# A change to a kernel

A Trainium2 kernel in raw Bass. Each change is traced through the code before it is run; then its result is given, and at the end why.

## The inputs

From the reference program:

~~~python
kernel_name = 'mk_adaln_d1_jaxref_r8_bc00a9'
~~~

The reference program's inputs, by name, type and shape:

~~~text
L0_attn_hidden_states: float32 [8, 512, 128]
L0_attn_Wq: float32 [128, 128]
L0_attn_bq: float32 [128]
L0_attn_Wk: float32 [128, 128]
L0_attn_bk: float32 [128]
L0_attn_Wv: float32 [128, 128]
L0_attn_bv: float32 [128]
L0_attn_Wo: float32 [128, 128]
L0_attn_bo: float32 [128]
L0_attn_rel_emb: float32 [257, 8]
L0_attn_M: float32 [16, 8, 8]
L0_attn_z: float32 [16, 8]
L0_attn_gate_alpha: float32 []
L0_ffn_gate_w: float32 [32, 128]
L0_ffn_gate_bias: float32 [32]
L0_ffn_w_gate: float32 [32, 64, 128]
L0_ffn_w_up: float32 [32, 64, 128]
L0_ffn_w_down: float32 [32, 128, 64]
L0_ffn_sh_gate: float32 [128, 128]
L0_ffn_sh_up: float32 [128, 128]
L0_ffn_sh_down: float32 [128, 128]
L0_c: float32 [8, 128]
L0_wmod: float32 [128, 768]
~~~

## The kernel

This version passes the check below. Parts that the changes do not touch are left out, as marked.

~~~python
from contextlib import ExitStack
import numpy as np
import concourse.bass as bass
from concourse import mybir
F32 = mybir.dt.float32
BF16 = mybir.dt.bfloat16
F32R = mybir.dt.float32r
ALU = mybir.AluOpType
ACT = mybir.ActivationFunctionType
AX_X = mybir.AxisListType.X
P = 128
B, S, D = 8, 512, 128
H, HD = 16, 8
HP = H // 2
KB = S // P
QG = 32
NG = S // QG
# ... lines 18 to 22 left out
E, I, G = 32, 64, 8
TOPG, TOPK = 4, 8
BLK = E * I // P
# ... lines 26 to 38 stand in the diff
    ctx = ExitStack()
    with ctx:
        def sb(name, shape, dt=F32):
            return ctx.enter_context(nc.sbuf_tensor(name, shape, dt))
        def sem(name):
            return ctx.enter_context(nc.semaphore(name))
        ident = sb("ident", [P, P])
        identb = sb("identb", [P, P], BF16)
        wq, wk, wv, wo = (sb(n, [P, D]) for n in ("wq", "wk", "wv", "wo"))
# ... lines 48 to 61 left out
        w_router = sb("w_router", [P, E])
        b_router = sb("b_router", [P, E])
        wg_hi, wg_lo, wu_hi, wu_lo = (
            sb(n, [P, BLK + 1, P], F32R) for n in ("wg_hi", "wg_lo", "wu_hi", "wu_lo"))
        wd = sb("wd", [P, BLK + 1, P])
# ... lines 67 to 72 stand in the diff
        rstd = sb("rstd", [P, KB])
# ... lines 74 to 76 left out
        q_pc, k_pc, far_pc = (sb(n, [P, 3, S], BF16) for n in ("q_pc", "k_pc", "far_pc"))
# ... lines 78 to 84 stand in the diff
        content_op = sb("content_op", [P, 2, S], BF16)
        rel_op = sb("rel_op", [P, 2, S], BF16)
        copied = sb("copied", [P, NCOPY, KB, S], BF16)
        key_max = sb("key_max", [P, NCOPY, S], BF16)
        col_max = sb("col_max", [P, KB, NG], BF16)
        max_rows = sb("max_rows", [KB * NG, P], BF16)
# ... lines 91 to 94 left out
        qrel = sb("qrel", [P, H, S], BF16)
# ... lines 96 to 116 stand in the diff
        top1, top2 = sb("top1", [P, KB * G]), sb("top2", [P, KB * G])
# ... lines 118 to 130 left out
        combine_pc = sb("combine_pc", [P, KB, 3, E], BF16)
# ... lines 132 to 140 left out
        ps = ctx.enter_context(nc.psum_tensor("ps", [P, 8, 512], F32))
        bank = [ps[:, n, :] for n in range(8)]
# ... lines 143 to 153 left out
        x_in, var_done, rstd_done, h_done, h_turned, h_t_done = (
            sem(n) for n in ("x_in", "var_done", "rstd_done", "h_done", "h_turned", "h_t_done"))
# ... lines 156 to 160 left out
        neg_part_done, neg_exp_done, sigma_done, linear_mm, linear_halves = (
            sem(n) for n in ("neg_part_done", "neg_exp_done", "sigma_done", "linear_mm", "linear_halves"))
        prep_chain, out_chain = sem("prep_chain"), sem("out_chain")
        operands_a, scores_a, scores_copied, half_maxima, key_maxima = (
            sem(n) for n in ("operands_a", "scores_a", "scores_copied", "half_maxima", "key_maxima"))
        max_turned, group_maxima, col_max_turned, max_rows_done, max_in = (
            sem(n) for n in ("max_turned", "group_maxima", "col_max_turned", "max_rows_done", "max_in"))
        handed_over, scores_b, exps, pv_done = (sem(n) for n in ("handed_over", "scores_b", "exps", "pv_done"))
        res_in, ctx_copied_a, ctx_copied_v, ctx_turned = (
            sem(n) for n in ("res_in", "ctx_copied_a", "ctx_copied_v", "ctx_turned"))
        comb_done, comb_turned, comb_t_done, attn_mm, attn_t_done, attn_turned, residual_done = (
            sem(n) for n in ("comb_done", "comb_turned", "comb_t_done", "attn_mm", "attn_t_done", "attn_turned",
                             "residual_done"))
        var2_done, rstd2_done, h2_done, h2_turned, h2_t_done, h2_split = (
            sem(n) for n in ("var2_done", "rstd2_done", "h2_done", "h2_turned", "h2_t_done", "h2_split"))
        logits_done, sigmoid_done, combine_done, combine_turned, combine_t_done = (
            sem(n) for n in ("logits_done", "sigmoid_done", "combine_done", "combine_turned", "combine_t_done"))
# ... lines 178 to 183 stand in the diff
                   max_stored]
# ... lines 185 to 198 left out
        RUNS = [(0, 3, 0, 0), (3, 2, 1, 0), (5, 1, 2, 0)]
# ... lines 200 to 217 stand in the diff
        block = ctx.enter_context(nc.Block())
        @block.sync
        def _(sp):
            def load(pairs, done):
                for dst, src in pairs:
                    sp.dma_start(dst, src).then_inc(done, 16)
            def load_x(b):
                sp.dma_start(x_pre[:], a["x"][bass.ds(b, 1)].rearrange("o (n p) d -> p (o n) d", p=P)
                             ).then_inc(x_in, 16)
            def load_for_output(b):
                sp.wait_ge(pv_done, ONE + NU * (b + 1))
                sp.nop(nofuse=True)
                sp.dma_start(x_res, a["x"][bass.ds(b, 1)].rearrange("o (n p) d -> p (o n) d", p=P)).then_inc(res_in, 16)
# ... lines 231 to 249 left out
            def load_stacks(b):
                sp.wait_ge(pieces_stored, ONE + 16 * N_STORES * (b + 1))
                sp.nop(nofuse=True)
                sp.wait_ge(scores_b, ONE + KB * NG * b)
                for s in range(2):
                    for r, (pq, _) in enumerate(PIECES):
                        rows = slice(SLOT * s + HD * r, SLOT * s + HD * (r + 1))
                        sp.dma_start(qst[rows, :, s, :], q_dram[0, pq].rearrange("(d a s) q -> s d a q", d=HD, s=2)[s]
                                     ).then_inc(stacks_in, 16)
                    for r, n, pq, pk in RUNS:
                        rows = slice(SLOT * s + HD * r, SLOT * s + HD * (r + n))
                        for dst, keys in ((kst, k_dram[0]), (kst_far, k_dram[1])):
                            sp.dma_start(dst[rows], keys[pk:pk + n].rearrange("r (d a s) q -> s (r d) a q", d=HD, s=2)[s]
                                         ).then_inc(stacks_in, 16)
                        sp.dma_start(qrel[rows].rearrange("p h q -> p (h q)"),
                                     q_dram[1 + s, pq].rearrange("(d h) q -> d (h q)", d=HD).unsqueeze(0).broadcast_to(
                                         [n, HD, H * S])).then_inc(stacks_in, 16)
            def load_maxima(b):
                sp.wait_ge(max_in, ONE + 32 * b)
                sp.nop(nofuse=True)
                sp.wait_ge(max_rows_done, b + 1)
                for a2 in range(2):
                    for s in range(2):
                        sp.dma_start(max_dram[s].rearrange("(c a) g q -> a c g q", a=2)[a2],
                                     max_rows[:, (2 * a2 + s) * QG:(2 * a2 + s + 1) * QG]).then_inc(max_stored, 16)
                sp.wait_ge(max_stored, ONE + 64 * (b + 1))
                sp.nop(nofuse=True)
                for s in range(2):
                    sp.dma_start(qst[SLOT * s + MROW:SLOT * s + MROW + 1, :, s, :],
                                 max_dram[s:s + 1].rearrange("s a g q -> s a (g q)")).then_inc(max_in, 16)
# ... lines 280 to 286 stand in the diff
            load(table_loads, tables_in)
            load(expert_loads, experts_in)
            store_pieces(0)
            sp.wait_ge(pool_set, POOL_SETS)
# ... lines 291 to 306 stand in the diff
        def _(pool):
# ... lines 308 to 361 left out
        def _(act):
# ... lines 363 to 374 left out
            def bias_k(b):
                act.wait_ge(far_pieces_done, ONE + b)
                act.wait_ge(k_mm, b + 1)
                act.activation(k_t[:], bank[3], ACT.Identity, bias=bk[:]).then_inc(k_biased, 1)
            def copy_lead(b):
                act.wait_ge(q_pieces_done, b + 1)
                act.wait_ge(lead_stored, ONE + 16 * b)
                act.copy(q_lead[:], q_pc[:, 0, :].rearrange("p (j i) -> p i j", i=H)).then_inc(lead_copied, 1)
# ... lines 383 to 394 stand in the diff
                    if n % UNIT == 0:
                        act.wait_ge(pv_done, ONE + NU * b + max(u - 1, 0))
                    act.wait_ge(scores_b, ONE + KB * NG * b + n + 1)
                    q0 = QG * (g % UNIT)
                    act.activation(probs[:, u % 2, :, q0:q0 + QG], bank[n % NT].rearrange("p (h q) -> p h q", q=QG),
                                   ACT.Exp, scale=SCORE_SCALE).then_inc(exps, 1)
                    if prepare_next and n == TURN_H:
                        turned_h(b + 1)
                    if prepare_next and n == MM_Q:
                        bias_q(b + 1)
                    if prepare_next and n == MM_K:
                        bias_k(b + 1)
# ... lines 407 to 465 stand in the diff
            dve.wait_ge(vec_set, 1)
# ... lines 467 to 483 left out
            def cut_table():
                const_link(dve.tensor_copy(rel_piece, rel32))
                const_link(dve.tensor_scalar(rel[:], rel_piece, piece_mask[:, 0:1], None, ALU.mult))
                for piece in (1, 2):
# ... lines 488 to 490 left out
                    ins = dve.scalar_tensor_tensor(rel[:], rel_piece, piece_mask[:, piece:piece + 1], rel[:],
# ... lines 492 to 513 left out
                def link(ins):
                    nonlocal count
                    count += 1
                    ins.then_inc(prep_chain, 1)
                    dve.wait_ge(prep_chain, PREP_LINKS * b + count)
# ... lines 519 to 532 left out
                def split(src, pc, done):
                    link(dve.tensor_copy(pc[:, 0, :], src[:]))
                    link(dve.tensor_tensor(rest[:], src[:], pc[:, 0, :], ALU.subtract))
                    link(dve.tensor_copy(pc[:, 1, :], rest[:]))
                    dve.tensor_tensor(pc[:, 2, :], rest[:], pc[:, 1, :], ALU.subtract).then_inc(done, 1)
# ... lines 538 to 582 left out
            def group_halves(b, g):
# ... lines 584 to 586 left out
                if g >= NCOPY:
                    dve.wait_ge(max_turned, NG * b + g - NCOPY + 1)
                dve.wait_ge(half_maxima, NG * b + g + 1)
                dve.tensor_tensor(key_max[:, g % NCOPY, :], half[:, 0, :], half[:, 1, :], ALU.max).then_inc(key_maxima, 1)
            def group_reduce(b, g):
# ... lines 592 to 605 stand in the diff
                    count += 1
                    ins.then_inc(out_chain, 1)
                    dve.wait_ge(out_chain, OUT_LINKS * b + count)
                def combine_heads():
# ... lines 610 to 613 left out
                    link(dve.tensor_tensor(comb.rearrange("p n (h d) -> p (n h) d", d=HD), local[:, :, 0:HD],
                                           den_inv[:].unsqueeze(2).broadcast_to([P, KB * H, HD]), ALU.mult))
# ... lines 616 to 624 stand in the diff
                    dve.wait_ge(sigmoid_done, b + 1)
                    link(dve.tensor_tensor(biased[:], score[:], b_router[:].unsqueeze(1).broadcast_to([P, KB, E]),
# ... lines 627 to 659 left out
                def weigh_experts():
# ... lines 661 to 667 left out
                    link(dve.tensor_copy(combine_pc[:, :, 0, :], combine[:]))
                    link(dve.tensor_tensor(combine_rest[:], combine[:], combine_pc[:, :, 0, :], ALU.subtract))
# ... lines 670 to 688 stand in the diff
                    if maxima_next and h == DVE_AT["hand"]:
                        hand_over(b + 1)
                    if h == DVE_AT["residual"]:
                        residual()
                        variance(link, x1, var2_done)
# ... lines 694 to 732 stand in the diff
            hand_over(0)
            for k in range(1, NG + LAG):
                if k <= NG:
                    group_halves(0, k - 1)
                if k >= LAG:
# ... lines 738 to 747 stand in the diff
            for m in range(6):
                last = pe.matmul(ps[:, 0, B * m:B * (m + 1)], wmod[:, D * m:D * (m + 1)], silu_c, start=True, stop=True)
            last.then_inc(mod_mm, 1)
            def turn(dst, src, identity):
                for n in range(KB):
                    last = pe.transpose(dst(n), src(n), identity)
# ... lines 754 to 761 stand in the diff
                pe.matmul(bank[3], w[:], h_t[:], start=True, stop=True).then_inc(done, 1)
            def project_v(b):
                pe.wait_ge(k_biased, b + 1)
                for n in range(KB):
                    last = pe.matmul(cut(bank[3], n), cut(h_t, n), wv[:], start=True, stop=True)
                last.then_inc(v_mm, 1)
            def linear_half(b, half):
# ... lines 769 to 772 left out
                else:
                    pe.wait_ge(linear_halves, ONE + 2 * b + 1)
                for n in range(2):
# ... lines 776 to 788 stand in the diff
                    last = pe.matmul(dst, cut(keys[:, 0, :], kb), content_op[:, g % 2, :], start=True,
                                     stop=not near(kb, g), skip_group_check=True)
                    for u in range(2 if near(kb, g) else 0):
                        t0 = P * kb - (QG * g + H * u) + S - 1
                        last = pe.matmul(dst.rearrange("p (h q) -> p h q", q=QG)[:, :, H * u:H * (u + 1)],
                                         rel_lead[:, t0:t0 + P], rel_op[:, g % 2, 256 * u:256 * (u + 1)],
# ... lines 795 to 811 stand in the diff
                dst = bank[n % NT]
                if n >= NT:
                    pe.wait_ge(exps, ONE + KB * NG * b + n - NT + 1)
                keys = kst if near(kb, g) else kst_far
                for hp in range(HP):
                    last = pe.matmul(dst[:, 2 * QG * hp:2 * QG * (hp + 1)], cut(keys[:, hp, :], kb),
# ... lines 818 to 820 left out
                for j in range(0, QG if near(kb, g) else 0, 2):
                    q0 = QG * g + j
                    t0 = P * kb - q0 + S - 1
# ... lines 824 to 836 stand in the diff
                        last = pe.matmul(ps[32 * j:32 * (j + 1), 4 + c, QU * half:QU * (half + 1)],
                                         v_ones[:, kb, 4 * c + j, :], probs[:, u % 2, 4 * c + j, :],
                                         start=(u == 0), stop=(kb == KB - 1), tile_position=(0, 32 * j),
# ... lines 840 to 855 stand in the diff
                        project(b + 1, wk, q_biased, k_mm)
                    if prepare_next and n == MM_V:
                        project_v(b + 1)
                    if prepare_next and n == MM_LIN0:
# ... lines 860 to 879 stand in the diff
                        pe.wait_ge(ctx_copied_v, 2 * b + 2)
                        for n in range(KB):
                            for c in range(4):
                                last = pe.transpose(cut(bank[4 + n], c), cut(ctx_t[:, c, :], n), ident[:])
# ... lines 884 to 943 stand in the diff
# ... lines 944 to 948 left out
# ... lines 949 to 955 stand in the diff
            pe.wait_ge(consts_ready, 4)
# ... lines 957 to 967 stand in the diff
    by_dim = lambda w: np.asarray(w).reshape(H, HD, -1).transpose(1, 0, 2).reshape(D, -1)
# ... lines 969 to 986 left out
    down = np.asarray(v["L0_ffn_w_down"]).transpose(0, 2, 1).reshape(BLK, P, D)
    down = np.concatenate([down, t(v["L0_ffn_sh_down"])[None]], 0).transpose(1, 0, 2)
# ... lines 989 to 1003 left out
        "sel": np.tile(np.eye(E, dtype=f), (3, 1)),
# ... lines 1005 to 1019 left out
~~~

## The check

Each version is built for the chip and then run in the instruction-level simulator with its race detector on. The run must end, and the outputs must be finite and agree with the reference within bounds. A version can fail by a data race, a semaphore race, a deadlock, NaN or inf, wrong values, a read of memory that it has not written, or a refusal by the build. The simulator fills memory that was never written with NaN and refuses most reads of bytes that still belong to an earlier tile.

## Change 1, to the kernel above

~~~diff
--- before.py
+++ after.py
@@ -26,13 +26,15 @@
 BIG = 3.0e38
 SCORE_SCALE = float(1.0 / np.sqrt(np.float32(HD)))
 NT = 3
+NLEAD = 2
+TURN_BANK, TAIL_BANK = 2, 3
 UNIT = 8
 NU = KB * NG // UNIT
 QU = QG * UNIT
-NGATED = 6
+NGATED = 2
 NCOPY = 2
 ONE = 1
-PREP_LINKS, OUT_LINKS = 18, 27
+PREP_LINKS, OUT_LINKS = 18, 26
 def near(kb, g):
     return abs(kb - g * QG // P) <= 1
 def build(nc, a, out):
@@ -67,6 +69,7 @@
         sel32 = sb("sel32", [3 * E, E])
         sel = sb("sel", [3 * E, E, I], BF16)
         x_pre = sb("x_pre", [P, KB, D])
+        v_new = x_pre
         mod_pre = sb("mod_pre", [P, 2])
         stats = sb("stats", [P, KB, 6])
         mean_var = sb("mean_var", [P, KB, 2])
@@ -78,7 +81,6 @@
         q_even, q_odd = sb("q_even", [P, 3, S], BF16), sb("q_odd", [P, 3, S], BF16)
         q_lead = sb("q_lead", [P, H, 2 * NG], BF16)
         sigma = sb("sigma", [P, S])
-        v_new = sb("v_new", [P, KB, D])
         linear_new = sb("linear_new", [P, KB, D])
         linear_den = sb("linear_den", [P, KB, H])
         lead = sb("lead", [P, H, 2 * NG], BF16)
@@ -96,21 +98,21 @@
         probs = sb("probs", [P, 2, H, QU])
         spare = probs[:].rearrange("p a h q -> p (a h q)")
         ctx_t = spare[:, 0:4 * S].rearrange("p (a q) -> p a q", a=4)
+        comb_t, attn_t, h2_t = ctx_t[:, 0, :], ctx_t[:, 1, :], ctx_t[:, 3, :]
+        h2_nat = spare[:, 2 * S:3 * S].rearrange("p (n d) -> p n d", d=D)
         comb = spare[:, 4 * S:5 * S].rearrange("p (n d) -> p n d", d=D)
-        comb_t = spare[:, 5 * S:6 * S]
-        gated = spare[:, 0:NGATED * S].rearrange("p (a q) -> p a q", a=NGATED)
-        silu_g = spare[:, 6 * S:8 * S].rearrange("p (a q) -> p a q", a=2)
+        x_res = spare[:, 5 * S:6 * S].rearrange("p (n d) -> p n d", d=D)
+        gated = spare[:, 6 * S:8 * S].rearrange("p (a q) -> p a q", a=NGATED)
+        silu_g = spare[:, 8 * S:10 * S].rearrange("p (a q) -> p a q", a=2)
         inner = spare[:, 10 * S:12 * S].rearrange("p (a q) -> p a q", a=2)
-        attn_t, y_t = spare[:, 8 * S:9 * S], spare[:, 9 * S:10 * S]
-        h2_nat = spare[:, 12 * S:13 * S].rearrange("p (n d) -> p n d", d=D)
-        h2_t = spare[:, 13 * S:14 * S]
-        x_res = spare[:, 14 * S:15 * S].rearrange("p (n d) -> p n d", d=D)
-        combine_t = spare[0:3 * E, 15 * S:15 * S + S // 2].bitcast(BF16)
+        y_t = spare[:, 12 * S:13 * S]
         h2_hi, h2_lo = sb("h2_hi", [P, S], F32R), sb("h2_lo", [P, S], F32R)
         mod_post = sb("mod_post", [P, 5])
         linear = sb("linear", [P, KB, D])
         den_inv = sb("den_inv", [P, KB * H])
-        x1 = sb("x1", [P, KB, D])
+        x1, x_keep = sb("x1", [P, KB, D]), sb("x_keep", [P, KB, D])
+        mod_y = sb("mod_y", [P, 1])
+        combine_t = sb("combine_t", [3 * E, S], BF16)
         score = sb("score", [P, KB, E])
         biased = sb("biased", [P, KB, E])
         pair_hi, pair_lo = sb("pair_hi", [P, KB * G, 2]), sb("pair_lo", [P, KB * G, 2])
@@ -178,6 +180,7 @@
         gate_mm, up_mm, spread_mm, silu_done, gated_done, inner_done, down_mm = (
             sem(n) for n in ("gate_mm", "up_mm", "spread_mm", "silu_done", "gated_done", "inner_done", "down_mm"))
         y_t_done, y_turned, x2_done, stored = (sem(n) for n in ("y_t_done", "y_turned", "x2_done", "stored"))
+        kept, h2_rounded = sem("kept"), sem("h2_rounded")
         carried = [h_done, x2_done, q_copies_done, stacks_in, operands_a, scores_b, pieces_stored, scores_a,
                    col_max_turned, max_in, exps, pv_done, comb_done, sigma_done, h_turned, far_pieces_done,
                    stored, linear_halves, linear_mm, handed_over, lead_copied, lead_stored,
@@ -200,18 +203,12 @@
         N_STACK = 2 * (len(PIECES) + 3 * len(RUNS))
         N_MAX = 2
         TURN_H, MM_Q, MM_K, MM_V, EXP_NEG, MM_LIN0, MM_LIN1 = 18, 21, 26, 34, 37, 42, 48
-        PE_AT = dict(context=2, comb=6, attn=8, attn_turn=10, h2=15, route=18, weights=25)
-        ACT_AT = dict(comb=6, attn=8, h2=15, route=18, weights=26)
-        DVE_AT = dict(comb=4, hand=8, residual=10, norm=13, split=17, rank=19, choose=19, weigh=23)
-        GATES, WEIGHTS = 9, 12
-        SECOND_NORM = 7
-        SLOTS = GATES + BLK + 2
-        weighted_at = {k: [] for k in range(SLOTS)}
-        for n in range(BLK + 1):
-            k = max(WEIGHTS, GATES + n + 1)
-            while len(weighted_at[k]) == 2:
-                k += 1
-            weighted_at[k].append(n)
+        PE_AT = dict(context=1, comb=4, attn=5, attn_turn=7, h2=13, route=16)
+        ACT_AT = dict(comb=4, attn=5, h2=13, route=16)
+        DVE_AT = dict(comb=1, hand=3, residual=8, norm=10, rank=17, choose=20, weigh=23)
+        FIRST_BLOCK = 1
+        SECOND_NORM = 4
+        SLOTS = FIRST_BLOCK + BLK + 2
         VALUES = (1, 3, 5, 7)
         POOL_SETS, VEC_SETS = 6, 4
         LAG = 2
@@ -280,7 +277,7 @@
             def store_out(b):
                 sp.wait_ge(x2_done, ONE + b + 1)
                 sp.nop(nofuse=True)
-                sp.dma_start(out[bass.ds(b, 1)].rearrange("o (n p) d -> p (o n) d", p=P), x1[:]).then_inc(stored, 16)
+                sp.dma_start(out[bass.ds(b, 1)].rearrange("o (n p) d -> p (o n) d", p=P), x_keep[:]).then_inc(stored, 16)
             load(mod_loads, mod_in)
             load_x(0)
             load(first_loads, first_in)
@@ -291,16 +288,20 @@
             sp.wait_ge(vec_set, VEC_SETS)
             load_stacks(0)
             load_maxima(0)
-            with sp.Fori(0, B - 1) as t:
-                sp.wait_ge(h_turned, ONE + t + 1)
+            def one_batch(b):
+                sp.wait_ge(handed_over, ONE + 2 * b + 1)
                 sp.nop(nofuse=True)
-                load_x(t + 1)
-                store_pieces(t + 1)
-                load_for_output(t)
-                load_stacks(t + 1)
-                load_maxima(t + 1)
-                store_out(t)
+                load_x(b + 1)
+                store_pieces(b + 1)
+                load_for_output(b)
+                load_stacks(b + 1)
+                load_maxima(b + 1)
+            one_batch(0)
+            with sp.Fori(1, B - 1) as t:
+                one_batch(t)
+                store_out(t - 1)
             load_for_output(B - 1)
+            store_out(B - 2)
             store_out(B - 1)
             sp.wait_ge(stored, ONE + 16 * B)
         @block.gpsimd
@@ -383,12 +384,12 @@
             def exp_negative(b):
                 act.wait_ge(neg_part_done, b + 1)
                 act.activation(sigma[:], sigma[:], ACT.Exp).then_inc(neg_exp_done, 1)
-            def copy_scores(b, g):
-                if g >= NCOPY:
+            def copy_scores(b, g, tiles):
+                if g >= NCOPY and 0 in tiles:
                     act.wait_ge(key_maxima, NG * b + g - NCOPY + 1)
-                for kb in range(KB):
+                for kb in tiles:
                     act.wait_ge(scores_a, ONE + KB * NG * b + KB * g + kb + 1)
-                    act.copy(copied[:, g % NCOPY, kb, :], bank[(KB * g + kb) % NT]).then_inc(scores_copied, 1)
+                    act.copy(copied[:, g % NCOPY, kb, :], bank[(KB * g + kb) % NLEAD]).then_inc(scores_copied, 1)
             def attend(b, prepare_next):
                 for n in range(KB * NG):
                     kb, g, u = n // NG, n % NG, n // UNIT
@@ -407,59 +408,74 @@
                         copy_lead(b + 1)
                     if prepare_next and n == EXP_NEG:
                         exp_negative(b + 1)
-            def after_attend(b, maxima_next):
+            def gate_block(f, n):
+                act.wait_ge(gate_mm, (BLK + 1) * f + n + 1)
+                if n >= 2:
+                    act.wait_ge(gated_done, (BLK + 1) * f + n - 1)
+                act.activation(silu_g[:, n % 2, :], bank[4], ACT.Silu).then_inc(silu_done, 1)
+            def scale_output(f):
+                act.wait_ge(kept, 2 * f + 1)
+                act.wait_ge(down_mm, (BLK + 1) * (f + 1))
+                act.activation(y_t, bank[7], ACT.Identity, scale=mod_y[:, 0:1]).then_inc(y_t_done, 1)
+            def after_attend(b, feed, maxima_next):
                 act.wait_ge(pv_done, ONE + NU * (b + 1))
                 for c in range(2):
                     act.copy(ctx_t[:, c, :], bank[4 + c]).then_inc(ctx_copied_a, 1)
                 def steps(h):
                     if h == ACT_AT["comb"]:
                         act.wait_ge(comb_turned, b + 1)
-                        act.copy(comb_t, bank[4]).then_inc(comb_t_done, 1)
+                        act.copy(comb_t, bank[TAIL_BANK]).then_inc(comb_t_done, 1)
                     if h == ACT_AT["attn"]:
                         act.wait_ge(attn_mm, b + 1)
-                        act.activation(attn_t, bank[5], ACT.Identity, bias=mod_post[:, 4:5],
+                        act.activation(attn_t, bank[TAIL_BANK], ACT.Identity, bias=mod_post[:, 4:5],
                                        scale=mod_post[:, 0:1]).then_inc(attn_t_done, 1)
                     if h == ACT_AT["h2"]:
                         act.wait_ge(h2_turned, b + 1)
-                        act.activation(h2_t, bank[6], ACT.Identity, bias=mod_post[:, 1:2],
+                        act.activation(h2_t, bank[TAIL_BANK], ACT.Identity, bias=mod_post[:, 1:2],
                                        scale=mod_post[:, 2:3]).then_inc(h2_t_done, 1)
                     if h == ACT_AT["route"]:
                         act.wait_ge(logits_done, b + 1)
-                        act.activation(score[:], ps[:, 7, 0:KB * E].rearrange("p (n e) -> p n e", e=E),
+                        act.activation(score[:], ps[:, TAIL_BANK, 0:KB * E].rearrange("p (n e) -> p n e", e=E),
                                        ACT.Sigmoid).then_inc(sigmoid_done, 1)
-                    if h == ACT_AT["weights"]:
-                        act.wait_ge(combine_turned, b + 1)
-                        act.copy(combine_t, bank[6].bitcast(BF16)[0:3 * E, 0:S]).then_inc(combine_t_done, 1)
                 for k in range(SLOTS):
-                    steps(2 * k)
+                    n = k - FIRST_BLOCK
+                    steps(3 * k)
                     if maxima_next and k < NG:
-                        copy_scores(b + 1, k)
-                    steps(2 * k + 1)
-                    if GATES <= k <= GATES + BLK:
-                        n = k - GATES
-                        act.wait_ge(gate_mm, (BLK + 1) * b + n + 1)
-                        if n >= 2:
-                            act.wait_ge(gated_done, (BLK + 1) * b + n - 1)
-                        act.activation(silu_g[:, n % 2, :], bank[4], ACT.Silu).then_inc(silu_done, 1)
-                act.wait_ge(down_mm, (BLK + 1) * (b + 1))
-                act.activation(y_t, bank[7], ACT.Identity, scale=mod_post[:, 3:4]).then_inc(y_t_done, 1)
+                        copy_scores(b + 1, k, (0, 1))
+                    steps(3 * k + 1)
+                    if feed and 0 <= n <= BLK:
+                        gate_block(b - 1, n)
+                    if maxima_next and k < NG:
+                        copy_scores(b + 1, k, (2, 3))
+                    steps(3 * k + 2)
+                if feed:
+                    scale_output(b - 1)
+                act.wait_ge(combine_turned, b + 1)
+                act.copy(combine_t[:], bank[TAIL_BANK].bitcast(BF16)[0:3 * E, 0:S]).then_inc(combine_t_done, 1)
+            def feed_last(f):
+                for n in range(BLK + 1):
+                    gate_block(f, n)
+                scale_output(f)
             turned_h(0)
             bias_q(0)
             bias_k(0)
             copy_lead(0)
             exp_negative(0)
             for g in range(NG):
-                copy_scores(0, g)
+                copy_scores(0, g, range(KB))
             act.wait_ge(experts_in, 16 * len(expert_loads))
             act.copy(wg_hi[:], wg32).then_inc(experts_hi, 1)
             act.copy(wu_hi[:], wu32).then_inc(experts_hi, 1)
             act.wait_ge(tables_in, 16 * len(table_loads))
             act.copy(sel[:], sel32[:].unsqueeze(2).broadcast_to([3 * E, E, I])).then_inc(consts_ready, 1)
-            with act.Fori(0, B - 1) as t:
+            attend(0, True)
+            after_attend(0, False, True)
+            with act.Fori(1, B - 1) as t:
                 attend(t, True)
-                after_attend(t, True)
+                after_attend(t, True, True)
             attend(B - 1, False)
-            after_attend(B - 1, False)
+            after_attend(B - 1, True, False)
+            feed_last(B - 1)
         @block.vector
         def _(dve):
             dve.memset(v_ones[:], 0.0).then_inc(vec_set, 1)
@@ -592,14 +608,43 @@
                 if g == 0:
                     dve.wait_ge(col_max_turned, ONE + b)
                 dve.wait_ge(max_turned, NG * b + g + 1)
-                dve.tensor_reduce(col_max[:, :, g], bank[3].bitcast(BF16)[:, 0:KB * P].rearrange(
+                dve.tensor_reduce(col_max[:, :, g], bank[TURN_BANK].bitcast(BF16)[:, 0:KB * P].rearrange(
                     "p (c k) -> p c k", k=P), AX_X, ALU.max).then_inc(group_maxima, 1)
             def negate_maxima(b):
                 dve.wait_ge(max_stored, ONE + 64 * b)
                 dve.wait_ge(col_max_turned, ONE + b + 1)
-                dve.tensor_scalar(max_rows[:], bank[3].bitcast(BF16)[0:KB * NG, 0:P], -1.0, None,
+                dve.tensor_scalar(max_rows[:], bank[TURN_BANK].bitcast(BF16)[0:KB * NG, 0:P], -1.0, None,
                                   ALU.mult).then_inc(max_rows_done, 1)
-            def after_attend(b, maxima_next):
+            def gate_block(f, n):
+                e = (BLK + 1) * f + n
+                dve.wait_ge(silu_done, e + 1)
+                dve.wait_ge(up_mm, e + 1)
+                dve.tensor_tensor(gated[:, n % NGATED, :], bank[5], silu_g[:, n % 2, :],
+                                  ALU.mult).then_inc(gated_done, 1)
+            def weigh_block(f, n):
+                if n >= 2:
+                    dve.wait_ge(down_mm, (BLK + 1) * f + n - 1)
+                dve.wait_ge(gated_done, (BLK + 1) * f + n + 1)
+                dve.wait_ge(spread_mm, BLK * f + n + 1)
+                dve.tensor_tensor(inner[:, n % 2, :], bank[6], gated[:, n % NGATED, :],
+                                  ALU.mult).then_inc(inner_done, 1)
+            def add_output(f):
+                dve.wait_ge(kept, 2 * f + 2)
+                dve.wait_ge(y_turned, f + 1)
+                dve.tensor_tensor(x_keep[:], bank[6].rearrange("p (n d) -> p n d", d=D), x_keep[:],
+                                  ALU.add).then_inc(x2_done, 1)
+            def split(b, feed):
+                dve.wait_ge(h2_t_done, b + 1)
+                if feed:
+                    dve.wait_ge(up_mm, (BLK + 1) * b)
+                dve.tensor_copy(h2_hi[:], h2_t).then_inc(h2_rounded, 1)
+                dve.wait_ge(h2_rounded, b + 1)
+                dve.tensor_tensor(h2_lo[:], h2_t, h2_hi[:], ALU.subtract).then_inc(h2_split, 1)
+            def keep(f):
+                dve.wait_ge(stored, ONE + 16 * f)
+                dve.tensor_copy(mod_y[:], mod_post[:, 3:4]).then_inc(kept, 1)
+                dve.tensor_copy(x_keep[:], x1[:]).then_inc(kept, 1)
+            def after_attend(b, feed, maxima_next):
                 count = 0
                 def link(ins):
                     nonlocal count
@@ -616,9 +661,8 @@
                     dve.tensor_tensor(comb, comb, linear[:], ALU.add).then_inc(comb_done, 1)
                 def residual():
                     dve.wait_ge(res_in, 16 * (b + 1))
-                    dve.wait_ge(stored, ONE + 16 * b)
                     dve.wait_ge(attn_turned, b + 1)
-                    dve.tensor_tensor(x1[:], bank[5].rearrange("p (n d) -> p n d", d=D), x_res,
+                    dve.tensor_tensor(x1[:], bank[TAIL_BANK].rearrange("p (n d) -> p n d", d=D), x_res,
                                       ALU.add).then_inc(residual_done, 1)
                     dve.wait_ge(residual_done, b + 1)
                 def rank_groups():
@@ -670,19 +714,6 @@
                     link(dve.tensor_copy(combine_pc[:, :, 1, :], combine_rest[:]))
                     dve.tensor_tensor(combine_pc[:, :, 2, :], combine_rest[:], combine_pc[:, :, 1, :],
                                       ALU.subtract).then_inc(combine_done, 1)
-                def gate_block(n):
-                    e = (BLK + 1) * b + n
-                    dve.wait_ge(silu_done, e + 1)
-                    dve.wait_ge(up_mm, e + 1)
-                    dve.tensor_tensor(gated[:, n % NGATED, :], bank[5], silu_g[:, n % 2, :],
-                                      ALU.mult).then_inc(gated_done, 1)
-                def weigh_block(n):
-                    if n >= 2:
-                        dve.wait_ge(down_mm, (BLK + 1) * b + n - 1)
-                    dve.wait_ge(gated_done, (BLK + 1) * b + n + 1)
-                    dve.wait_ge(spread_mm, BLK * b + n + 1)
-                    dve.tensor_tensor(inner[:, n % 2, :], bank[6], gated[:, n % NGATED, :],
-                                      ALU.mult).then_inc(inner_done, 1)
                 def steps(h):
                     if h == DVE_AT["comb"]:
                         combine_heads()
@@ -694,39 +725,44 @@
                     if h == DVE_AT["norm"]:
                         dve.wait_ge(rstd2_done, b + 1)
                         normalise(x1, h2_nat, h2_done)
-                    if h == DVE_AT["split"]:
-                        dve.wait_ge(h2_t_done, b + 1)
-                        link(dve.tensor_copy(h2_hi[:], h2_t))
-                        dve.tensor_tensor(h2_lo[:], h2_t, h2_hi[:], ALU.subtract).then_inc(h2_split, 1)
                     if h == DVE_AT["rank"]:
                         rank_groups()
                     if h == DVE_AT["choose"]:
                         choose_experts()
                     if h == DVE_AT["weigh"]:
                         weigh_experts()
+                if feed:
+                    dve.wait_ge(kept, 2 * b)
                 batch_columns(mod_post, 2, 5, b)
                 dve.wait_ge(pv_done, ONE + NU * (b + 1))
                 for c in range(2, 4):
                     dve.tensor_copy(ctx_t[:, c, :], bank[4 + c]).then_inc(ctx_copied_v, 1)
                 for k in range(SLOTS):
-                    steps(2 * k)
+                    n = k - FIRST_BLOCK
+                    steps(3 * k)
                     if maxima_next and 1 <= k <= NG:
                         group_halves(b + 1, k - 1)
-                    steps(2 * k + 1)
+                    steps(3 * k + 1)
                     if maxima_next and LAG <= k < NG + LAG:
                         group_reduce(b + 1, k - LAG)
                     if maxima_next and k == NG + LAG:
                         negate_maxima(b + 1)
-                    if GATES <= k <= GATES + BLK:
-                        gate_block(k - GATES)
-                    for n in weighted_at[k]:
-                        if n < BLK:
-                            weigh_block(n)
-                dve.wait_ge(y_turned, b + 1)
-                dve.tensor_tensor(x1[:], bank[6].rearrange("p (n d) -> p n d", d=D), x1[:],
-                                  ALU.add).then_inc(x2_done, 1)
+                    if feed and 0 <= n <= BLK:
+                        gate_block(b - 1, n)
+                    steps(3 * k + 2)
+                    if feed and 0 <= n < BLK:
+                        weigh_block(b - 1, n)
+                split(b, feed)
+                if feed:
+                    add_output(b - 1)
                 if count != OUT_LINKS:
                     raise ValueError(f"OUT_LINKS is {count}")
+            def feed_last(f):
+                for n in range(BLK + 1):
+                    gate_block(f, n)
+                    if n < BLK:
+                        weigh_block(f, n)
+                add_output(f)
             prepare(0, first=True)
             dve.wait_ge(tables_in, 16 * len(table_loads))
             dve.tensor_copy(rel_lead[:], rel_lead32).then_inc(rel_lead_ready, 1)
@@ -738,10 +774,16 @@
                     group_reduce(0, k - LAG)
             negate_maxima(0)
             cut_table()
-            with dve.Fori(0, B - 1) as t:
+            prepare(1)
+            after_attend(0, False, True)
+            with dve.Fori(1, B - 1) as t:
+                keep(t - 1)
                 prepare(t + 1)
-                after_attend(t, True)
-            after_attend(B - 1, False)
+                after_attend(t, True, True)
+            keep(B - 2)
+            after_attend(B - 1, True, False)
+            keep(B - 1)
+            feed_last(B - 1)
         @block.tensor
         def _(pe):
             pe.wait_ge(silu_c_done, 1)
@@ -754,8 +796,11 @@
                 return last
             def cut(tile, n):
                 return tile[:, P * n:P * (n + 1)]
-            def turn_h(b):
+            def turn_h(b, after=None):
                 pe.wait_ge(h_done, ONE + b + 1)
+                if after is not None:
+                    pe.nop(nofuse=True)
+                    pe.wait_ge(combine_t_done, after)
                 turn(lambda n: cut(bank[3], n), lambda n: x_pre[:, n, :], ident[:]).then_inc(h_turned, 1)
             def project(b, w, before, done):
                 pe.wait_ge(before, b + 1)
@@ -776,13 +821,14 @@
                     last = pe.matmul(ps[:, 3, (D + H) * n:(D + H) * (n + 1)], cut(sigma, 2 * half + n), mz[:],
                                      start=True, stop=True)
                 last.then_inc(linear_mm, 1)
-            def lead_scores(b, g):
-                pe.wait_ge(operands_a, ONE + 2 * NG * b + 2 * g + 2)
-                for kb in range(KB):
+            def lead_scores(b, g, tiles):
+                if 0 in tiles:
+                    pe.wait_ge(operands_a, ONE + 2 * NG * b + 2 * g + 2)
+                for kb in tiles:
                     n = KB * g + kb
-                    dst = bank[n % NT]
-                    if n >= NT:
-                        pe.wait_ge(scores_copied, KB * NG * b + n - NT + 1)
+                    dst = bank[n % NLEAD]
+                    if n >= NLEAD:
+                        pe.wait_ge(scores_copied, KB * NG * b + n - NLEAD + 1)
                     else:
                         pe.wait_ge(exps, ONE + KB * NG * b)
                     keys = k_pc if near(kb, g) else far_pc
@@ -795,17 +841,15 @@
                                          start=False, stop=(u == 1), skip_group_check=True)
                     last.then_inc(scores_a, 1)
             def turn_maxima(b, g):
-                if g == 0:
-                    pe.wait_ge(linear_halves, ONE + 2 * (b + 1))
-                else:
+                if g > 0:
                     pe.wait_ge(group_maxima, NG * b + g)
                 pe.wait_ge(key_maxima, NG * b + g + 1)
-                turn(lambda c: cut(bank[3].bitcast(BF16), c), lambda c: cut(key_max[:, g % NCOPY, :], c),
+                turn(lambda c: cut(bank[TURN_BANK].bitcast(BF16), c), lambda c: cut(key_max[:, g % NCOPY, :], c),
                      identb[:]).then_inc(max_turned, 1)
             def turn_col_max(b):
                 pe.wait_ge(group_maxima, NG * (b + 1))
                 pe.nop(nofuse=True)
-                pe.transpose(bank[3].bitcast(BF16)[0:KB * NG, 0:P], col_max[:].rearrange("p c g -> p (c g)"),
+                pe.transpose(bank[TURN_BANK].bitcast(BF16)[0:KB * NG, 0:P], col_max[:].rearrange("p c g -> p (c g)"),
                              identb[:]).then_inc(col_max_turned, 1)
             def full_scores(b, n):
                 kb, g = n // NG, n % NG
@@ -824,13 +868,14 @@
                     last = pe.matmul(by_query[:, :, j:j + 2], rel[:, t0:t0 + P], qrel[:, :, q0:q0 + 2],
                                      start=False, stop=(j == QG - 2), skip_group_check=True)
                 last.then_inc(scores_b, 1)
-            def values(b, u, quarters):
+            def values(b, u, quarters, fed):
                 kb, half = u // 2, u % 2
                 if u == 0 and 0 in quarters:
                     pe.wait_ge(handed_over, ONE + 2 * b + 2)
                     pe.nop(nofuse=True)
-                    pe.wait_ge(x2_done, ONE + b)
-                    pe.nop(nofuse=True)
+                    if fed is not None:
+                        pe.wait_ge(x2_done, ONE + fed)
+                        pe.nop(nofuse=True)
                 pe.wait_ge(exps, ONE + KB * NG * b + UNIT * (u + 1))
                 for c in quarters:
                     for j in range(4):
@@ -840,16 +885,16 @@
                                          skip_group_check=True)
                 if 3 in quarters:
                     last.then_inc(pv_done, 1)
-            def attend(b, prepare_next):
+            def attend(b, prepare_next, fed=None):
                 pe.wait_ge(stacks_in, ONE + 16 * N_STACK * (b + 1))
                 pe.nop(nofuse=True)
                 pe.wait_ge(max_in, ONE + 16 * N_MAX * (b + 1))
                 for n in range(KB * NG):
                     full_scores(b, n)
                     if n >= UNIT and n % UNIT in VALUES:
-                        values(b, n // UNIT - 1, [VALUES.index(n % UNIT)])
+                        values(b, n // UNIT - 1, [VALUES.index(n % UNIT)], fed)
                     if prepare_next and n == TURN_H:
-                        turn_h(b + 1)
+                        turn_h(b + 1, None if fed is None else b)
                     if prepare_next and n == MM_Q:
                         project(b + 1, wq, h_t_done, q_mm)
                     if prepare_next and n == MM_K:
@@ -860,20 +905,40 @@
                         linear_half(b + 1, 0)
                     if prepare_next and n == MM_LIN1:
                         linear_half(b + 1, 1)
-                values(b, NU - 1, range(4))
-            def after_attend(b, maxima_next):
-                def two_part_product(dst, w_hi, w_lo):
-                    pe.matmul(dst, w_lo, h2_hi[:], start=True, stop=False)
-                    pe.matmul(dst, w_hi, h2_lo[:], start=False, stop=False)
-                    return pe.matmul(dst, w_hi, h2_hi[:], start=False, stop=True)
-                def down(n):
-                    if n < BLK:
-                        pe.wait_ge(inner_done, BLK * b + n + 1)
-                        src = inner[:, n % 2, :]
-                    else:
-                        pe.wait_ge(gated_done, (BLK + 1) * (b + 1))
-                        src = gated[:, n % NGATED, :]
-                    pe.matmul(bank[7], wd[:, n, :], src, start=(n == 0), stop=(n == BLK - 1)).then_inc(down_mm, 1)
+                values(b, NU - 1, range(4), fed)
+            def two_part_product(dst, w_hi, w_lo):
+                pe.matmul(dst, w_lo, h2_hi[:], start=True, stop=False)
+                pe.matmul(dst, w_hi, h2_lo[:], start=False, stop=False)
+                return pe.matmul(dst, w_hi, h2_hi[:], start=False, stop=True)
+            def gate_block(f, n):
+                if n >= 1:
+                    pe.wait_ge(silu_done, (BLK + 1) * f + n)
+                else:
+                    pe.wait_ge(h2_split, f + 1)
+                two_part_product(bank[4], wg_hi[:, n, :], wg_lo[:, n, :]).then_inc(gate_mm, 1)
+            def up_block(f, n):
+                if n >= 1:
+                    pe.wait_ge(gated_done, (BLK + 1) * f + n)
+                two_part_product(bank[5], wu_hi[:, n, :], wu_lo[:, n, :]).then_inc(up_mm, 1)
+            def spread_block(f, n):
+                if n == 0:
+                    pe.wait_ge(combine_t_done, f + 1)
+                else:
+                    pe.wait_ge(inner_done, BLK * f + n)
+                pe.matmul(bank[6], sel[:, 2 * n:2 * n + 2, :].rearrange("p e i -> p (e i)"), combine_t[:],
+                          start=True, stop=True).then_inc(spread_mm, 1)
+            def down_block(f, n):
+                if n < BLK:
+                    pe.wait_ge(inner_done, BLK * f + n + 1)
+                    src = inner[:, n % 2, :]
+                else:
+                    pe.wait_ge(gated_done, (BLK + 1) * (f + 1))
+                    src = gated[:, n % NGATED, :]
+                pe.matmul(bank[7], wd[:, n, :], src, start=(n == 0), stop=(n == BLK)).then_inc(down_mm, 1)
+            def turn_output(f):
+                pe.wait_ge(y_t_done, f + 1)
+                turn(lambda n: cut(bank[6], n), lambda n: cut(y_t, n), ident[:]).then_inc(y_turned, 1)
+            def after_attend(b, feed, maxima_next):
                 def steps(h):
                     if h == PE_AT["context"]:
                         pe.wait_ge(ctx_copied_a, 2 * b + 2)
@@ -884,60 +949,64 @@
                         last.then_inc(ctx_turned, 1)
                     if h == PE_AT["comb"]:
                         pe.wait_ge(comb_done, ONE + b + 1)
-                        turn(lambda n: cut(bank[4], n), lambda n: comb[:, n, :], ident[:]).then_inc(comb_turned, 1)
+                        turn(lambda n: cut(bank[TAIL_BANK], n), lambda n: comb[:, n, :], ident[:]).then_inc(comb_turned, 1)
                     if h == PE_AT["attn"]:
                         pe.wait_ge(comb_t_done, b + 1)
-                        pe.matmul(bank[5], wo[:], comb_t, start=True, stop=True).then_inc(attn_mm, 1)
+                        pe.matmul(bank[TAIL_BANK], wo[:], comb_t, start=True, stop=True).then_inc(attn_mm, 1)
                     if h == PE_AT["attn_turn"]:
                         pe.wait_ge(attn_t_done, b + 1)
-                        turn(lambda n: cut(bank[5], n), lambda n: cut(attn_t, n), ident[:]).then_inc(attn_turned, 1)
+                        turn(lambda n: cut(bank[TAIL_BANK], n), lambda n: cut(attn_t, n), ident[:]).then_inc(attn_turned, 1)
                     if h == PE_AT["h2"]:
                         pe.wait_ge(h2_done, b + 1)
-                        turn(lambda n: cut(bank[6], n), lambda n: h2_nat[:, n, :], ident[:]).then_inc(h2_turned, 1)
+                        turn(lambda n: cut(bank[TAIL_BANK], n), lambda n: h2_nat[:, n, :], ident[:]).then_inc(h2_turned, 1)
                     if h == PE_AT["route"]:
                         pe.wait_ge(h2_t_done, b + 1)
                         for n in range(KB):
-                            last = pe.matmul(ps[:, 7, E * n:E * (n + 1)], cut(h2_t, n), w_router[:],
+                            last = pe.matmul(ps[:, TAIL_BANK, E * n:E * (n + 1)], cut(h2_t, n), w_router[:],
                                              start=True, stop=True)
                         last.then_inc(logits_done, 1)
-                    if h == PE_AT["weights"]:
-                        pe.wait_ge(combine_done, b + 1)
-                        turn(lambda n: bank[6].bitcast(BF16)[0:3 * E, P * n:P * (n + 1)],
-                             lambda n: combine_pc[:, n, :, :].rearrange("p s e -> p (s e)"),
-                             identb[:]).then_inc(combine_turned, 1)
                 for k in range(SLOTS):
-                    steps(2 * k)
+                    n = k - FIRST_BLOCK
+                    steps(3 * k)
                     if maxima_next and k < NG:
-                        lead_scores(b + 1, k)
-                    steps(2 * k + 1)
+                        lead_scores(b + 1, k, (0, 1))
+                    steps(3 * k + 1)
+                    if feed and 0 <= n <= BLK:
+                        gate_block(b - 1, n)
+                    if maxima_next and k < NG:
+                        lead_scores(b + 1, k, (2,))
+                    if feed and 0 <= n <= BLK:
+                        up_block(b - 1, n)
+                    if maxima_next and k < NG:
+                        lead_scores(b + 1, k, (3,))
+                    steps(3 * k + 2)
+                    if feed and 0 <= n < BLK:
+                        spread_block(b - 1, n)
+                    if feed and 1 <= n <= BLK:
+                        down_block(b - 1, n - 1)
                     if maxima_next and LAG <= k < NG + LAG:
                         turn_maxima(b + 1, k - LAG)
                     if maxima_next and k == NG + LAG:
                         turn_col_max(b + 1)
-                    if GATES <= k <= GATES + BLK:
-                        n = k - GATES
-                        if n >= 1:
-                            pe.wait_ge(silu_done, (BLK + 1) * b + n)
-                        else:
-                            pe.wait_ge(h2_split, b + 1)
-                        two_part_product(bank[4], wg_hi[:, n, :], wg_lo[:, n, :]).then_inc(gate_mm, 1)
-                        if n >= 1:
-                            pe.wait_ge(gated_done, (BLK + 1) * b + n)
-                        two_part_product(bank[5], wu_hi[:, n, :], wu_lo[:, n, :]).then_inc(up_mm, 1)
-                    for n in weighted_at[k]:
-                        if n < BLK:
-                            if n == 0:
-                                pe.wait_ge(combine_t_done, b + 1)
-                            else:
-                                pe.wait_ge(inner_done, BLK * b + n)
-                            pe.matmul(bank[6], sel[:, 2 * n:2 * n + 2, :].rearrange("p e i -> p (e i)"), combine_t,
-                                      start=True, stop=True).then_inc(spread_mm, 1)
-                        if 1 <= n < BLK:
-                            down(n - 1)
-                down(BLK)
-                down(BLK - 1)
-                pe.wait_ge(y_t_done, b + 1)
-                turn(lambda n: cut(bank[6], n), lambda n: cut(y_t, n), ident[:]).then_inc(y_turned, 1)
+                if feed:
+                    down_block(b - 1, BLK)
+                pe.wait_ge(combine_done, b + 1)
+                turn(lambda n: bank[TAIL_BANK].bitcast(BF16)[0:3 * E, P * n:P * (n + 1)],
+                     lambda n: combine_pc[:, n, :, :].rearrange("p s e -> p (s e)"),
+                     identb[:]).then_inc(combine_turned, 1)
+                if feed:
+                    turn_output(b - 1)
+                pe.wait_ge(h2_split, b + 1)
+            def feed_last(f):
+                for n in range(BLK + 1):
+                    gate_block(f, n)
+                    up_block(f, n)
+                    if n < BLK:
+                        spread_block(f, n)
+                    if n >= 1:
+                        down_block(f, n - 1)
+                down_block(f, BLK)
+                turn_output(f)
             pe.wait_ge(first_in, 16 * len(first_loads))
             turn_h(0)
             project(0, wq, h_t_done, q_mm)
@@ -949,7 +1018,7 @@
             pe.wait_ge(rel_lead_ready, 1)
             for k in range(NG + LAG):
                 if k < NG:
-                    lead_scores(0, k)
+                    lead_scores(0, k, range(KB))
                 if k >= LAG:
                     turn_maxima(0, k - LAG)
             turn_col_max(0)
@@ -957,11 +1026,14 @@
             pe.wait_ge(vec_set, VEC_SETS)
             pe.wait_ge(tables_in, 16 * len(table_loads))
             pe.wait_ge(experts_in, 16 * len(expert_loads))
-            with pe.Fori(0, B - 1) as t:
-                attend(t, True)
-                after_attend(t, True)
-            attend(B - 1, False)
-            after_attend(B - 1, False)
+            attend(0, True)
+            after_attend(0, False, True)
+            with pe.Fori(1, B - 1) as t:
+                attend(t, True, t - 1)
+                after_attend(t, True, True)
+            attend(B - 1, False, B - 2)
+            after_attend(B - 1, True, False)
+            feed_last(B - 1)
 def _layouts(v):
     f = np.float32
     t = lambda w: np.ascontiguousarray(np.asarray(w).T)
~~~

### Trace

1. Hunks in order.
 - Constants: `NLEAD = 2`, banks `TURN_BANK, TAIL_BANK = 2, 3`, `NGATED = 2`, `OUT_LINKS` 26.
 - Buffers: `v_new` becomes `x_pre`; `comb_t`, `attn_t`, `h2_t`, `h2_nat`, `x_res`, `gated`, `silu_g`, `inner`, `y_t` move inside `spare`; new `x_keep`, `mod_y`, `combine_t`.
 - Semaphores `kept`, `h2_rounded`; step tables at 3 per slot; SLOTS = 1 + 16 + 2 = 19.
 - SP: `load_x` waits `handed_over`, and `store_out(t - 1)` trails.
 - ACT, DVE, PE: the expert blocks of batch b-1 run inside `after_attend(b)`, with `feed_last(B - 1)` at the end.
 - PE: `turn_h` gains a wait, `turn_maxima` loses `linear_halves`, `values` waits `x2_done` by `fed`.

2. Count of links. `split` used one `link`; it now uses `h2_rounded`. 27 - 1 = 26 agrees with the constant. `h2_rounded` reaches b+1 before the `h2_lo` subtraction, so that same-engine read is covered.

3. Space. `v_new` frees 2048 bytes per partition. `x_keep` adds 2048, `combine_t` 1024, `mod_y` 4 before any padding. Growth is about 1 KiB; the total cannot be formed from the printed lines.

4. `v_new = x_pre`. Can `load_x(b+1)` overwrite values still needed? SP waits `handed_over >= ONE + 2b + 1`, the first increment of `hand_over(b)`. Whether the first copy is the one that reads `v_new` stands in lines left out. The printed part shows a deliberate ordering after the hand-over starts, and nothing against it.

5. `spare` layout, 16 S floats: ctx 0-4, comb 4-5, x_res 5-6, gated 6-8, silu 8-10, inner 10-12, y_t 12-13. `comb_t` lands on context part 0. ACT writes it after `comb_turned`, and PE issued the context transposes before those of comb; matmuls complete in program order, so the old bytes were read. `h2_nat` (part 2) is written after `attn_turned`, and `h2_t` (part 3) after `h2_turned`. Both hold.

6. Can exps of batch b+1 overwrite `h2_t` while DVE splits it? PE ends with `pe.wait_ge(h2_split, b + 1)` before `full_scores(b+1, 0)`, and ACT waits on `scores_b`. `y_t`, `inner` and the last `gated` are PE operands read before that point. Protected.

7. `h2_hi` and `h2_lo` of batch b overwrite those of b-1. `split` waits `up_mm >= 17*b`; for b=1 that is 17, all of batch 0's blocks. `combine_t` is written after `combine_turned` b+1, which PE issues after its last spread of b-1. Ordered.

8. `x_keep`: `keep(f)` waits `stored >= ONE + 16f`. For f=0 this is the initial 1; for f=6 it is 97, given by stores 0..5, and SP has done store_out(5) in its t=6 trip. `kept` is 2f+2 after it; `after_attend(b)` waits 2b, equal to that. `keep(7)` waits 113, given by `store_out(6)`, which follows `add_output(6)`. No cycle.

9. Slot deadlock, middle trip k=5, n=4. PE needs silu 3, gated 3, inner 3, and `turn_maxima(3)` needs group maximum 2; all come from slot 4. DVE `group_reduce(3)` needs that PE transpose, which needs nothing from DVE slot 5. ACT silu 4 needs gated 2. The loop advances. First trip k=0 has no block; k=17 does n=16 and `down_block(15)`; k=18 does `turn_col_max`.

10. Second norm. DVE slot 3 has done `group_halves(0..2)` when it waits `rstd2_done`. The older position, slot 6 with `SECOND_NORM = 7`, had 0..5. The gap to the constant is the same (2 done, 4 against 5 done, 7), although the Pool lines are left out.

11. Banks 0-3. `turn_maxima` writes bank 2; the preceding `lead_scores` waited for all exps of the previous batch. Attend's next use of bank 2 waits `max_in`, which follows `max_rows_done`. Bank 3 goes comb, attn, attn turn, h2, logits, combine, each behind its reader's semaphore. `turn_h(b+1, b)` waits `combine_t_done >= b`, which `after_attend(b-1)` supplies.

12. Banks 4-7 in the loop. Context transposes fill 4-7 at step 1; `gate_block(b-1, 0)` comes at k=1 after step 4, where PE waits `comb_done`. DVE has read all four by then. Bank 6 holds the output turn of b-1 at the end; the next writer is `values(b+1, 0)`, which waits `x2_done >= ONE + fed`. For b+1=2, fed=1: 2, met by `add_output(0)`. Ordered.

13. Banks 4-7 at the tail, where no `values` follows. PE: `turn_output(6)` writes bank 6 and raises `y_turned` to 7; then `pe.wait_ge(h2_split, 8)`; then `feed_last(7)`. Does anything make PE wait for DVE's read of bank 6 in `add_output(6)`?
 - DVE order is `split(7)`, then `add_output(6)`: `dve.tensor_tensor(x_keep[:], bank[6]...)`, raising `x2_done`. `h2_split` was raised before this read, so it does not cover it.
 - `gate_block(7, 0)` waits only `h2_split >= 8`. `up_block(7, 0)` waits nothing.
 - `spread_block(7, 0)` waits `combine_t_done >= 8`. ACT raises that after `combine_turned`, which PE issued before `turn_output(6)`. ACT never waits `x2_done`.
 - `spread_block(7, 0)` then does `pe.matmul(bank[6], ..., start=True, stop=True)`.
 PE's only `x2_done` wait is in `values`, not reached again. The read of bank 6 by DVE and the write by PE are unordered, on the same bank and all quadrants. The PSUM page of the Trainium skill says that such pairs need a semaphore by bank and quadrant, since hardware does not arbitrate.

14. Neighbours of that place. Bank 4 and bank 5 are free, because `down_block(6, BLK)` waited `gated_done` for every block. Bank 7 was read by ACT before `y_t_done`, which `turn_output(6)` waited on. `inner` and `gated` writes follow `add_output` on DVE. Only bank 6 is open.

15. Forecast. The steady loop appears ordered, and no deadlock or uninitialised read was found. The first fault expected is the data race on bank 6 at the start of `feed_last(B - 1)`: six matmuls stand between in time, but no semaphore does. A detector that goes by ordering should report it. The remaining doubt is a detector that goes by actual overlap.

Verdict before the run: it fails with a data race (chance of passing: 14 in 100).

### Result

The version failed with a data race.

~~~text
PsumBankConflict: PSUM bank conflict (core 0): DVE READ(ps) and the earlier PE WRITE(ps) both use PSUM bank 6, partitions 0-31, and nothing orders them: the earlier instruction is PE instruction #13306 and engine DVE is only synchronized with PE instructions through #13299.
Prior Instruction I-9780 :  PE Matmult wait:S[combine_t_done]>=8 out=[dt.float32@ps_set+3072:[[4096, 128], [1, 512]]] in=[dt.bfloat16@combine_t_set:[[512, 96], [1, 512]], dt.bfloat16@sel_set:[[2048, 96], [1, 128]]] start_tensor_calc=True stop_tensor_calc=True tile_size=(128, 128) tile_position=(0, 0)  update:S[spread_mm]++1
Current Instruction I-3500 : DVE TensorTensor wait:S[y_turned]>=7 out=[dt.float32@x_keep_set:[[512, 128], [1, 512]]] in=[dt.float32@ps_set+3072:[[4096, 128], [1, 512]], dt.float32@x_keep_set:[[512, 128], [1, 512]]] op=AluOpType.add  update:S[x2_done]++1
~~~

## Trying a fix

Step 13 found this fault: PE #13306 is `spread_block(7, 0)`, waiting only `combine_t_done` >= 8 while writing bank 6, and the DVE read is `add_output(6)`, waiting `y_turned` >= 7. DVE's knowledge of PE stops at #13299. `feed_last` on PE needs `x2_done` >= ONE + 7.

~~~diff
--- before.py
+++ after.py
@@ -999,4 +999,6 @@
                 pe.wait_ge(h2_split, b + 1)
             def feed_last(f):
+                pe.wait_ge(x2_done, ONE + f)
+                pe.nop(nofuse=True)
                 for n in range(BLK + 1):
                     gate_block(f, n)
~~~

The wait asks for 8: the initial 1 and the seven increments of `add_output(0)` to `add_output(6)`, so bank 6 is read before `feed_last` writes it. `add_output(6)` needs only `turn_output(6)`, already issued, so no cycle arises. The later increment from `add_output(7)` follows PE's last `y_turned`. No buffer or link count changes. A fault later in the unreached tail remains possible, though its other banks and buffers recount as ordered. Chance of passing: 88 in 100.

The patched version passed the check.

The run confirms that this one wait clears the only reported conflict; the patched version was not run on a chip. The patch cures the fault. At the head of `feed_last`, the wait also holds back `gate_block(7, 0)` and `up_block(7, 0)`, which write banks 4 and 5, so their overlap with `add_output(6)` is given up. It could stand just before the first `spread_block` instead; that placement was not run. The try says that `add_output(6)` needs only `turn_output(6)`, but it also waits `kept` >= 14. DVE's own `keep(6)` raises that earlier, so there is still no cycle.

## Why change 1 failed

The deciding rule, from the message and the PSUM page of the Trainium skill, is that two engines on one bank and quadrant need an ordering. In the loop `values` supplied it by waiting `x2_done` before writing bank 6 again. Before the change, the last batch's output turn had no writer of that bank after it. On a chip nothing orders the failing version's pair either, and an overlap would raise `PSUM_COLLISION` or spoil the sum. Whether the matmuls in between outlast the read there is not run.

The trace in hindsight. The forecast was right, and step 13 decided it, down to the bank and the two instructions. Step 10 miscounts: "2 done, 4 against 5 done, 7". Halves 0..2 are three done and 0..5 are six done; the gap is one in both cases, so its conclusion of an equal gap stands. Step 1 lists `inner` among the buffers that move, but its line, `10 * S:12 * S` of `spare`, is unchanged. Steps 4 and 10 rest in part on left-out lines of `hand_over` and Pool. The result settles the doubt in step 15: the message reports missing order. The patched version passes with only the `x2_done` wait and its `nop` added, so the check found no further fault in `v_new`, the slot order or the norm placement.

To carry over. When work is moved into the next iteration and a drain call is added after the loop, list every wait that the loop's next trip supplied for each PSUM bank, and check that the drain's first writer of that bank is ordered after the last reader on another engine, by such a wait or through other semaphores.
